# A change to a kernel

A Trainium2 kernel in Tile for eight cores. Each change is traced through the code before it is run; then its result is given, and at the end why.

## The inputs

From the reference program:

~~~python
kernel_name = 'mk_cond_seq_d1_seqx_r2_beb6f3'
def setup_float32(seed: int=0):
    np.random.seed(seed)
    _w = jnp.asarray
    def _rec_inputs():
        import jax
        import jax.numpy as jnp
        _rk = jax.random.key(0)
        x = 1.648e-05 + 1 * jax.random.normal(jax.random.fold_in(_rk, 1), (2, 2048, 576), jnp.float32)
        _lenS = 2048 - jax.random.randint(jax.random.fold_in(_rk, 7), (2,), 0, max(1, 2048 // 4) + 1, jnp.int32)
        _lenS2 = 2048 - jax.random.randint(jax.random.fold_in(_rk, 8), (2,), 0, max(1, 2048 // 4) + 1, jnp.int32)
        cond_1152 = 0.00914911 + 1.00357 * jax.random.normal(jax.random.fold_in(_rk, 11), (2, 576), jnp.float32)
        return (x, cond_1152)
    x, cond_1152 = _rec_inputs()
    def _L0_cond_setup():
        import jax, jax.numpy as jnp
        import numpy as np
        HID = 576
        HEADS = 16
        HD = HID // HEADS
        MLP = int(HID * 4.0)
        def _ln(x, eps, gamma=None, beta=None):
            mu = jnp.mean(x, axis=-1, keepdims=True)
            var = jnp.mean(jnp.square(x - mu), axis=-1, keepdims=True)
            y = (x - mu) / jnp.sqrt(var + eps)
            if gamma is not None:
                y = y * gamma + beta
            return y
        key = jax.random.key(0)
        ks = jax.random.split(key, 12)
        B, N, C = (8, 512, HID)
        s = lambda k, *sh: jax.random.normal(k, sh, dtype=jnp.float32) * 0.02
        return {'x': jax.random.normal(ks[0], (B, N, C), dtype=jnp.float32), 'c': jax.random.normal(ks[1], (B, C), dtype=jnp.float32), 'w_qkv': s(ks[2], C, 3 * C), 'b_qkv': jnp.zeros((3 * C,), jnp.float32), 'w_proj': s(ks[3], C, C), 'b_proj': jnp.zeros((C,), jnp.float32), 'qn_g': jnp.ones((HD,), jnp.float32), 'qn_b': jnp.zeros((HD,), jnp.float32), 'kn_g': jnp.ones((HD,), jnp.float32), 'kn_b': jnp.zeros((HD,), jnp.float32), 'w1': s(ks[4], C, MLP), 'b1': jnp.zeros((MLP,), jnp.float32), 'w2': s(ks[5], MLP, C), 'b2': jnp.zeros((C,), jnp.float32), 'w_ada': s(ks[6], C, 6 * C), 'b_ada': jnp.zeros((6 * C,), jnp.float32)}
    _L0_cond_all = _L0_cond_setup()
    _L0_cond_in = {k: v for k, v in _L0_cond_all.items() if k in ('w_qkv', 'b_qkv', 'w_proj', 'b_proj', 'qn_g', 'qn_b', 'kn_g', 'kn_b', 'w1', 'b1', 'w2', 'b2', 'w_ada', 'b_ada')}
    del _L0_cond_all
    return {'x': x, 'cond_1152': cond_1152, 'L0_cond_w_qkv': _L0_cond_in['w_qkv'], 'L0_cond_b_qkv': _L0_cond_in['b_qkv'], 'L0_cond_w_proj': _L0_cond_in['w_proj'], 'L0_cond_b_proj': _L0_cond_in['b_proj'], 'L0_cond_qn_g': _L0_cond_in['qn_g'], 'L0_cond_qn_b': _L0_cond_in['qn_b'], 'L0_cond_kn_g': _L0_cond_in['kn_g'], 'L0_cond_kn_b': _L0_cond_in['kn_b'], 'L0_cond_w1': _L0_cond_in['w1'], 'L0_cond_b1': _L0_cond_in['b1'], 'L0_cond_w2': _L0_cond_in['w2'], 'L0_cond_b2': _L0_cond_in['b2'], 'L0_cond_w_ada': _L0_cond_in['w_ada'], 'L0_cond_b_ada': _L0_cond_in['b_ada']}
def setup_inputs():
    return {k: jnp.asarray(v).astype(jnp.bfloat16) for k, v in setup_float32(0).items()}
~~~

## The kernel

This version passes the check below.

~~~python
import numpy as np
import ml_dtypes
import concourse.bass as bass
import concourse.tile as tile
from concourse import mybir
BF = mybir.dt.bfloat16
F32 = mybir.dt.float32
ALU = mybir.AluOpType
ACTF = mybir.ActivationFunctionType
AX = mybir.AxisListType
ET = mybir.EngineType
PSUM = bass.MemoryType.PSUM
GROUPS = [list(range(8))]
C = 576
NT = 16
NCH = 4
CH = 512
NH = 18
SLACK = 400
LIMIT = 40.0
def input_shard_spec():
    cores = ("core_a", "core_b", "hbm")
    return {
        "x": (None, cores, None),
        "L0_cond_w_ada": (None, cores),
        "L0_cond_b_ada": (cores,),
    }
def kernel(tc, ins, outs):
    nc = tc.nc
    x, out = ins["x"], outs[0]
    cond = ins["cond_1152"]
    w_qkv, b_qkv = ins["L0_cond_w_qkv"], ins["L0_cond_b_qkv"]
    w_proj, b_proj = ins["L0_cond_w_proj"], ins["L0_cond_b_proj"]
    qn_g, qn_b, kn_g = ins["L0_cond_qn_g"], ins["L0_cond_qn_b"], ins["L0_cond_kn_g"]
    w1, b1 = ins["L0_cond_w1"], ins["L0_cond_b1"]
    w2, b2 = ins["L0_cond_w2"], ins["L0_cond_b2"]
    w_ada, b_ada = ins["L0_cond_w_ada"], ins["L0_cond_b_ada"]
    bf = ml_dtypes.bfloat16
    cm = np.zeros((128, 384), np.float32)
    cm[:, 0:128] = np.eye(128)
    cm[36, 128:192] = 1
    cm[100, 192:256] = 1
    cm[0, 256:320] = 1
    cm[1, 320:384] = 1
    d_cm = nc.inline_tensor(cm.astype(bf), name="c_mats")
    own_np = np.zeros((8, 2, 1), np.float32)
    for r in range(8):
        own_np[r, r % 2, 0] = 1
    d_own = nc.inline_tensor(own_np.astype(bf), name="c_own")
    with (
        tc.tile_pool(name="const", bufs=1) as cst,
        tc.tile_pool(name="bigp", bufs=2) as bigp,
        tc.tile_pool(name="work", bufs=2) as wk,
        tc.tile_pool(name="small", bufs=4) as sm,
        tc.tile_pool(name="pp", bufs=6) as pp,
        tc.tile_pool(name="post", bufs=1) as po,
        tc.tile_pool(name="ps_s", bufs=2, space=PSUM) as ps_s,
        tc.tile_pool(name="ps_o", bufs=1, space=PSUM) as ps_o,
        tc.tile_pool(name="ps_g", bufs=2, space=PSUM) as ps_g,
    ):
        def gtile(shape, dt=F32):
            return ps_g.tile(shape, dt, name="g", tag="g")
        def otile(i, shape=(128, CH), dt=F32):
            return ps_o.tile(list(shape), dt, name=f"o{i}", tag=f"o{i}")
        def stile(shape=(128, 2, CH), dt=F32):
            return ps_s.tile(list(shape), dt, name="s", tag="s")
        epsc = cst.tile([128, 4], F32, name="epsc")
        nc.vector.memset(epsc[:, 0:1], 1e-6)
        nc.vector.memset(epsc[:, 1:2], 1e-5)
        nc.vector.memset(epsc[:, 2:3], 0.0)
        nc.vector.memset(epsc[:, 3:4], 1.0)
        nc.scalar.preload_act_table_set("natural_log_exp_and_others")
        crow = cst.tile([2, 640], BF, name="crow")
        nc.vector.memset(crow[:, 576:640], 0.0)
        nc.scalar.dma_start(out=crow[:, 0:576], in_=cond[:, :])
        cmat = cst.tile([128, 384], BF, name="cmat")
        nc.sync.dma_start(out=cmat[:], in_=d_cm[:, :])
        ident, dsel, bsel = cmat[:, 0:128], cmat[:, 128:256], cmat[0:2, 256:384]
        xown = cst.tile([128, NCH, C], BF, name="xown")
        def load_x(g):
            for b in range(2):
                nc.sync.dma_start(out=xown[64 * b:64 * b + 64, 2 * g:2 * g + 2, :],
                                  in_=x[b, 128 * g:128 * g + 128, :].rearrange("(c t) n -> t c n", t=64))
        gv = cst.tile([1, 3, 128], BF, name="gv")
        nc.gpsimd.memset(gv[:, 0, :], 1.0)
        nc.gpsimd.memset(gv[:, 1, :], 6.0)
        nc.gpsimd.memset(gv[:, 2, :], 0.0)
        for i, v in enumerate((qn_g, kn_g, qn_b)):
            nc.gpsimd.dma_start(out=gv[:, i, :].rearrange("p (a d) -> p a d", a=2)[:, :, 0:36],
                                in_=v[:].unsqueeze(0).partition_broadcast(2).rearrange("a o d -> o a d"))
        load_x(0)
        wada = po.tile([128, 5, 432], BF, name="wada", tag="hT", bufs=2)
        nc.scalar.dma_start(out=wada[:, 0:4, :], in_=w_ada[0:512, :].rearrange("(k p) n -> p k n", p=128))
        nc.scalar.dma_start(out=wada[0:64, 4, :], in_=w_ada[512:576, :])
        nc.gpsimd.dma_start(out=wada[64:65, 4, :], in_=b_ada[:].unsqueeze(0))
        pid = nc.sync.partition_id()
        hg = pid // 2
        own = cst.tile([2, 1], BF, name="own")
        nc.sync.dma_start(out=own[:], in_=d_own[bass.ds(pid, 1), :, :].rearrange("o a b -> (o a) b"))
        wq = po.tile([128, 5, 432], BF, name="wq", tag="hT", bufs=2)
        gsl = bass.ds(hg, 1)
        wqs = w_qkv[0:512, :].rearrange("(k p) (j g n) -> p k g j n", p=128, j=3, g=4)
        for j in range(3):
            nc.sync.dma_start(out=wq[:, 0:4, j * 144:(j + 1) * 144],
                              in_=wqs[:, :, gsl, j, :].rearrange("p k o n -> p k (o n)"))
        nc.sync.dma_start(out=wq[0:64, 4, :].rearrange("p (j n) -> p j n", j=3),
                          in_=w_qkv[512:576, :].rearrange("p (j g n) -> p g j n", j=3, g=4)[:, gsl].rearrange("p o j n -> p (o j) n"))
        nc.sync.dma_start(out=wq[64:65, 4, :].rearrange("p (j n) -> p j n", j=3),
                          in_=b_qkv.rearrange("(j g n) -> g j n", j=3, g=4)[gsl])
        load_x(1)
        wproj = cst.tile([128, 8, C], BF, name="wproj")
        for r, q in ((32, 0), (32, 1)):
            nc.vector.memset(wproj[r:r + 32, 4 * q:4 * q + 4, :], 0.0)
        wps = w_proj.rearrange("(t a d) n -> a d t n", a=2, d=36)
        bpb = cst.tile([128, 2, C], BF, name="bpb")
        w1t = cst.tile([128, 5, 2304], BF, name="w1t")
        w2t = cst.tile([128, NH, C], BF, name="w2t")
        def late_loads():
            last = xT[NCH - 1]
            for w in (bpb[0:1, :, 0], w1t[0:1, :, 0], w2t[0:1, :, 0]):
                nc.vector.tensor_copy(out=w, in_=last[0:1, 0, 0, 0:1].to_broadcast([1, w.shape[-1]]))
            nc.vector.tensor_copy(out=w1t[0:65, 4, 0:1], in_=last[0:65, 0, 0, 0:1])
            for r in (32, 96):
                nc.vector.tensor_copy(out=wproj[r:r + 4, 0, 0:1], in_=last[r:r + 4, 0, 0, 0:1])
            nc.sync.dma_start(out=bpb[:, 0, :], in_=b_proj[:].partition_broadcast(128))
            nc.sync.dma_start(out=bpb[:, 1, :], in_=b2[:].partition_broadcast(128))
            for a in range(2):
                nc.sync.dma_start(out=wproj[64 * a:64 * a + 36, :, :], in_=wps[a])
            nc.sync.dma_start(out=w1t[64:65, 4, :], in_=b1[:].unsqueeze(0))
            nc.sync.dma_start(out=w1t[0:64, 4, :], in_=w1[512:576, :])
            for k in range(4):
                nc.sync.dma_start(out=w1t[:, k, :], in_=w1[128 * k:128 * k + 128, :])
            for k in range(0, NH, 6):
                nc.sync.dma_start(out=w2t[:, k:k + 6, :], in_=w2[128 * k:128 * k + 768, :].rearrange("(k p) n -> p k n", p=128))
        halfc = cst.tile([1, 1], F32, name="halfc")
        nc.gpsimd.memset(halfc[:], 0.5)
        mhalf = cst.tile([128, 8], F32, name="mhalf")
        nc.gpsimd.memset(mhalf[:], -0.5)
        xh, knq = [], []
        for i in range(2):
            t = cst.tile([128, 640], BF, name=f"xh{i}")
            nc.gpsimd.memset(t[:, 577:640], 0.0)
            nc.gpsimd.memset(t[:, 576:577], 1.0)
            xh.append(t)
        def ln_stats(src, width):
            st = sm.tile([128, 2, 6], F32, name="st")
            h = width // 2
            for i in range(2):
                nc.vector.bn_stats(out=st[:, i, :], in_=src[:, i * h:(i + 1) * h])
            mv = sm.tile([128, 2], F32, name="mv")
            nc.vector.bn_aggr(out=mv[:], in_=st[:])
            return mv
        def spin(n):
            w = stile()
            for i in range(n):
                nc.tensor.matmul(w[:, i % 2, 0:384], lhsT=ident, rhs=cmat[:], start=True, stop=True)
        KT = cst.tile([128, 2, 2048], BF, name="KT")
        V = cst.tile([128, NT, 4, 64], BF, name="V")
        nc.gpsimd.memset(V[:, :, :, 37:64], 0.0)
        nc.gpsimd.memset(V[:, :, :, 36:37], 1.0)
        kq = cst.tile([128, 4, 8, 64], BF, name="kq")
        nc.gpsimd.memset(kq[:, :, :, 37:64], 0.0)
        nc.gpsimd.memset(kq[:, :, 4:8, 36:37], 1.0)
        mine = cst.tile([2, 432], BF, name="mine")
        every = cst.tile([2, 8, 432], BF, name="every")
        ev = every[:].rearrange("p r f -> p (r f)")
        xT = [cst.tile([128, 5, 8, 64], BF, name=f"xT{c}") for c in range(NCH)]
        lnr = {}
        def ln_s(c):
            lnr[c] = ln_stats(xown[:, c, :], C), sm.tile([128, 2], F32, name="rs")
        def ln_a(c):
            mv, rs = lnr[c]
            nc.scalar.activation(rs[:, 0:1], mv[:, 1:2], ACTF.Ln, bias=epsc[:, 0:1])
            nc.scalar.activation(rs[:, 1:2], rs[:, 0:1], ACTF.Exp, scale=-0.5)
        def ln_b(c):
            mv, rs = lnr[c]
            nc.vector.tensor_scalar(xh[c % 2][:, 0:C], xown[:, c, :], mv[:, 0:1], rs[:, 1:2], ALU.subtract, ALU.mult)
        xsrc = {}
        def ln_tr(c):
            tp = otile(c % 2, (128, 5, 128), BF)
            for k in range(5):
                nc.tensor.transpose(tp[:, k, :], xh[c % 2][:, k * 128:(k + 1) * 128], ident)
            return tp
        def ln_ev(c, tp, n):
            xs = bigp.tile([128, 4, 2, 5, 64], BF, name="big", tag="big")
            for h in range(n):
                nc.scalar.copy(out=xs[:, h], in_=tp[:].rearrange("p k (b t) -> p b k t", b=2))
            xsrc[c] = xs
        def ln_rep(c, n):
            flat = xsrc[c][:].rearrange("p h b k t -> p h (b k t)")
            src = flat[:, 0:2, :] if n == 2 else flat[:, 0:1, :].to_broadcast([128, 3, 640])
            (nc.vector if n == 2 else nc.gpsimd).tensor_copy(out=flat[:, n:4, :], in_=src)
        def send_x(cc, c):
            cc.remote_dma_broadcast_einops(xT[c][:], xsrc[c][:].rearrange("p h b k t -> p (h b) k t"),
                                           remote_sem=cc.sems[c], rearrange="R p S k t -> S p k R t")
            cc.wait_inc(cc.sems[c], 16, acquire=[xT[c][:]])
        QTs = {}
        def new_qt(c):
            QTs[c] = cst.tile([128, 2, CH], BF, name=f"QT{c}")
        flag = cst.tile([1, 1], mybir.dt.int32, name="flag")
        ws = cst.tile([128, 5, 432], BF, name="ws")
        def tok(t):
            return xT[t // 4][:].rearrange("p k r t -> p k (r t)")[:, :, (t % 4) * 128:(t % 4) * 128 + 128]
        def proj_part(m, t, lo, n, ks):
            xt = tok(t)
            for k in ks:
                r = 128 if k < 4 else 65
                nc.tensor.matmul(m, lhsT=xt[0:r, k, :], rhs=ws[0:r, k, lo:lo + n], start=k == 0, stop=k == 4)
        def tr(tp, slot, lo):
            for pr in range(2):
                nc.tensor.transpose(tp[:, pr, :], slot[:, lo + 2 * pr:lo + 2 * pr + 2, :].rearrange("p a b -> p (a b)"), ident)
        with (
            tc.manual_schedule(engines={ET.PE, ET.Activation, ET.DVE}),
            tc.collective(replica_groups=GROUPS, shared_outs=[every[:]] + [r[:] for r in xT], sems=5) as cc,
        ):
            ct_ps = gtile([128, 5, 2], BF)
            for k in range(5):
                nc.tensor.transpose(ct_ps[:, k, :], crow[:, k * 128:(k + 1) * 128], ident[0:2, 0:2])
            spin(10)
            cneg = cst.tile([128, 10], F32, name="cneg")
            ctf = ct_ps[:].rearrange("p a b -> p (a b)")
            ce = cst.tile([128, 10], F32, name="ce")
            nc.vector.tensor_scalar(cneg[:], ctf, -1.0, 80.0, ALU.mult, ALU.min)
            nc.scalar.activation(ce[:], cneg[:], ACTF.Exp)
            nc.scalar.activation(cneg[:], ce[:], ACTF.Ln, bias=epsc[:, 3:4])
            nc.scalar.activation(ce[:], cneg[:], ACTF.Exp, scale=-1.0)
            siluT = cst.tile([128, 5, 2], BF, name="siluT")
            nc.vector.tensor_tensor(siluT[:].rearrange("p a b -> p (a b)"), ctf, ce[:], ALU.mult)
            nc.vector.memset(siluT[64:65, 4, :], 1.0)
            nc.vector.memset(wproj[96:128, 0:4, :], 0.0)
            mod_ps = gtile([2, 432])
            for k in range(5):
                n = 128 if k < 4 else 65
                nc.tensor.matmul(mod_ps[:], lhsT=siluT[0:n, k, :], rhs=wada[0:n, k, :], start=k == 0, stop=k == 4)
            ln_s(0)
            ln_a(0)
            ln_s(1)
            ln_a(1)
            ln_b(0)
            gain = cst.tile([128, 4], F32, name="gain")
            gg = cst.tile([1, 2, 36], F32, name="gg")
            gst = cst.tile([1, 4], F32, name="gst")
            gb16 = cst.tile([1, 128], BF, name="gb16")
            negm = cst.tile([128, 1], BF, name="negm")
            nc.gpsimd.tensor_tensor(gg[:, 0, :], gv[:, 0, 0:36], gv[:, 1, 0:36], ALU.mult)
            nc.gpsimd.tensor_tensor(gg[:, 1, :], gv[:, 2, 0:36], gv[:, 1, 0:36], ALU.mult)
            nc.gpsimd.tensor_tensor(gg[:, 1, :], gg[:, 1, :], gg[:, 1, :], ALU.mult)
            nc.scalar.copy(out=mine[:], in_=mod_ps[:])
            cc.remote_dma_broadcast_einops(every[:], mine[:], remote_sem=cc.sems[4], repeat="R p f -> S p R f")
            cc.wait_inc(cc.sems[4], 16, acquire=[every[:]])
            tp0 = ln_tr(0)
            xs0 = bigp.tile([128, 4, 2, 5, 64], BF, name="big", tag="big")
            xsrc[0] = xs0
            t0 = tp0[:].rearrange("p k (b t) -> p b k t", b=2)
            nc.scalar.copy(out=xs0[:, 0], in_=t0)
            nc.vector.tensor_copy(out=xs0[:, 1], in_=t0)
            ln_rep(0, 2)
            send_x(cc, 0)
            spin(14)
            wsum = cst.tile([128, 5, 8], F32, name="wsum")
            wv4 = wq[:, :, 0:288].rearrange("p k (h d) -> p k h d", d=36)
            def means(lo, hi, r):
                nc.vector.tensor_reduce(wsum[0:r, lo:hi], wv4[0:r, lo:hi], axis=AX.X, op=ALU.add)
                nc.vector.tensor_scalar_mul(wsum[0:r, lo:hi], wsum[0:r, lo:hi], 1.0 / 36.0)
            def centre(eng, k):
                r = 128 if k < 4 else 65
                eng.tensor_tensor(wv4[0:r, k], wv4[0:r, k],
                                  wsum[0:r, k, :].unsqueeze(2).to_broadcast([r, 8, 36]), ALU.subtract)
            means(0, 2, 128)
            centre(nc.gpsimd, 0)
            centre(nc.gpsimd, 1)
            means(2, 4, 128)
            centre(nc.gpsimd, 2)
            centre(nc.vector, 3)
            means(4, 5, 65)
            centre(nc.vector, 4)
            mc_ps = gtile([128, 10])
            for j in (1, 0):
                for k in range(5):
                    lo = j * C + k * 128
                    nc.tensor.matmul(mc_ps[:, j * 5 + k:j * 5 + k + 1], lhsT=ev[:, lo:lo + 128], rhs=own[:],
                                     start=True, stop=True)
            spin(3)
            shT = cst.tile([128, 5], BF, name="shT")
            sc1 = cst.tile([128, 5], F32, name="sc1")
            nc.vector.tensor_copy(out=shT[:], in_=mc_ps[:, 0:5])
            nc.vector.memset(shT[64:65, 4:5], 1.0)
            nc.vector.tensor_scalar_add(sc1[:], mc_ps[:, 5:10], 1.0)
            cst_ps = gtile([128, 432])
            for k in (0, 1, 3, 4, 2):
                n = 128 if k < 4 else 65
                nc.tensor.matmul(cst_ps[64:65, :], lhsT=shT[0:n, k:k + 1], rhs=wq[0:n, k, :], start=k == 0, stop=k == 2)
            for k in (0, 3, 1, 4, 2):
                n = 128 if k < 4 else 64
                if k in (1, 3):
                    nc.scalar.activation(ws[0:n, k, :], wq[0:n, k, :], ACTF.Copy, scale=sc1[0:n, k:k + 1])
                else:
                    nc.vector.tensor_scalar_mul(ws[0:n, k, :], wq[0:n, k, :], sc1[0:n, k:k + 1])
            nc.vector.tensor_copy(out=ws[64:65, 4, :], in_=cst_ps[64:65, :])
            ln_b(1)
            ln_s(2)
            ln_a(2)
            spin(2)
            g_ps = gtile([128, 4])
            for i in range(3):
                nc.tensor.matmul(g_ps[:, i:i + 1], lhsT=gv[:, i, :], rhs=gv[:, 0, 40:41], start=True, stop=True)
            nc.vector.tensor_reduce(gst[:, 0:1], gg[:, 0, :], axis=AX.X, op=ALU.max, apply_absolute_value=True)
            nc.vector.tensor_reduce(gst[:, 1:2], gg[:, 1, :], axis=AX.X, op=ALU.add)
            nc.gpsimd.tensor_tensor(gst[:, 2:3], gst[:, 1:2], halfc[:], ALU.pow)
            nc.vector.tensor_copy(out=gain[:, 2:4], in_=g_ps[:, 1:3])
            nc.vector.tensor_scalar(gain[:, 0:1], g_ps[:, 0:1], gain[:, 2:3], 1.0 / 6.0, ALU.mult, ALU.mult)
            nc.vector.tensor_scalar(gain[:, 1:2], gain[:, 3:4], gain[:, 2:3], 1.0 / 6.0, ALU.mult, ALU.mult)
            nc.vector.tensor_scalar(gst[:, 3:4], gst[:, 0:1], -6.0, gst[:, 2:3], ALU.mult, ALU.subtract)
            nc.gpsimd.tensor_scalar(flag[:], gst[:, 3:4], -LIMIT, None, ALU.is_le)
            nc.vector.tensor_copy(out=gb16[:], in_=gst[:, 3:4].to_broadcast([1, 128]))
            ln_b(2)
            ln_s(3)
            sps = [stile((128, 2, 512)) for u in range(2)]
            for t in range(4):
                proj_part(sps[t // 2][:, t % 2, 0:288], t, 0, 288, range(5))
                if t == 1:
                    tp1 = ln_tr(1)
            mb_ps = gtile([128, 1])
            nc.tensor.matmul(mb_ps[:], lhsT=gb16[:], rhs=gv[:, 0, 40:41], start=True, stop=True)
            nc.vector.tensor_copy(out=negm[:], in_=mb_ps[:])
            nc.vector.tensor_copy(out=kq[:, :, 0:4, 36:37], in_=negm[:].unsqueeze(1).unsqueeze(1).to_broadcast([128, 4, 4, 1]))
            vps = []
            for u in range(2):
                vps.append(gtile([128, 2, 144]))
                for i in range(2):
                    proj_part(vps[u][:, i, :], 2 * u + i, 288, 144, range(5))
            tp2 = ln_tr(2)
            new_qt(0)
            ss, sq = [], []
            for u in range(2):
                sq.append(wk.tile([128, 2, 288], BF, name="hsq"))
                ss.append(sm.tile([128, 2, 16], F32, name="hss"))
                nc.scalar.activation(sq[u][:], sps[u][:, :, 0:288], ACTF.Square)
                if u == 0:
                    ln_ev(1, tp1, 1)
                    ln_rep(1, 1)
                    send_x(cc, 1)
                nc.vector.tensor_reduce(ss[u][:, 0, :], sq[u][:].rearrange("p i (h d) -> p (i h) d", d=36), axis=AX.X, op=ALU.add)
            ln_a(3)
            ln_b(3)
            tp3 = ln_tr(3)
            for u in range(2):
                nc.scalar.activation(ss[u][:, 1, :], ss[u][:, 0, :], ACTF.Ln, bias=epsc[:, 1:2], scale=1.0 / 36.0)
                nc.scalar.activation(ss[u][:, 0, :], ss[u][:, 1, :], ACTF.Exp, scale=-0.5)
                nc.scalar.copy(out=V[:, 2 * u:2 * u + 2, :, 0:36], in_=vps[u][:].rearrange("p i (h d) -> p i h d", d=36))
            for u in range(2):
                nc.vector.tensor_tensor(kq[:, 2 * u:2 * u + 2, :, 0:36],
                                        sps[u][:, :, 0:288].rearrange("p i (h d) -> p i h d", d=36),
                                        ss[u][:, 0, :].rearrange("p (i h) -> p i h", i=2).unsqueeze(3).to_broadcast([128, 2, 8, 36]),
                                        ALU.mult)
            for u in range(2):
                tq = stile((128, 2, 256), BF)
                tk = gtile([128, 2, 256], BF)
                for i in range(2):
                    tr(tq[:, :, 128 * i:128 * i + 128], kq[:, 2 * u + i], 0)
                for i in range(2):
                    tr(tk[:, :, 128 * i:128 * i + 128], kq[:, 2 * u + i], 4)
                qd = QTs[0][:, :, 256 * u:256 * u + 256]
                if u == 0:
                    nc.scalar.activation(qd, tq[:], ACTF.Identity, bias=gain[:, 1:2], scale=gain[:, 0:1])
                else:
                    nc.vector.tensor_scalar(qd, tq[:], gain[:, 0:1], gain[:, 1:2], ALU.mult, ALU.add)
                nc.vector.tensor_copy(out=KT[:, :, 256 * u:256 * u + 256], in_=tk[:])
            ln_ev(2, tp2, 1)
            ln_rep(2, 1)
            send_x(cc, 2)
            ln_ev(3, tp3, 1)
            ln_rep(3, 1)
            send_x(cc, 3)
            nc.vector.memset(wproj[96:128, 4:8, :], 0.0)
        def evac_k(t, tp):
            nc.vector.tensor_copy(out=KT[:, :, t * 128:(t + 1) * 128], in_=tp)
        def evac_q(t, tp):
            j = t % 4
            nc.vector.tensor_scalar(QTs[t // 4][:, :, j * 128:(j + 1) * 128], tp, gain[:, 0:1], gain[:, 1:2],
                                    ALU.mult, ALU.add)
        def norm_pool(sb, dst, n):
            sq = wk.tile([128, n, 36], BF, name="sq")
            nc.vector.tensor_tensor(sq[:], sb, sb, ALU.mult)
            ss = sm.tile([128, 2, n], F32, name="ss")
            nc.vector.tensor_reduce(ss[:, 0, :], sq[:], axis=AX.X, op=ALU.add)
            nc.vector.tensor_scalar(ss[:, 0, :], ss[:, 0, :], 1.0 / 36.0, 1e-5, ALU.mult, ALU.add)
            nc.gpsimd.tensor_tensor(ss[:, 1, :], ss[:, 0, :], mhalf[:, 0:n], ALU.pow)
            nc.gpsimd.tensor_tensor(dst[:, :, 0:36], sb, ss[:, 1, :].unsqueeze(2).to_broadcast([128, n, 36]), ALU.mult)
        def qkv_chain(lo, hi):
            done, rstd = {}, {}
            rows = {}
            for t in range(lo, hi + 3):
                if t < hi:
                    if t % 4 == 0:
                        new_qt(t // 4)
                    m = gtile([128, 432])
                    proj_part(m[:], t, 0, 432, range(0, 3))
                    yield 630, 0, OPEN
                    proj_part(m[:], t, 0, 432, range(3, 5))
                    sb = wk.tile([128, 8, 36], BF, name="qks", bufs=4)
                    nc.vector.tensor_copy(out=sb[:].rearrange("p a b -> p (a b)"), in_=m[:, 0:288])
                    sq = wk.tile([128, 8, 36], BF, name="sq")
                    nc.vector.tensor_tensor(sq[:], sb[:], sb[:], ALU.mult)
                    ss = sm.tile([128, 2, 8], F32, name="ss")
                    nc.vector.tensor_reduce(ss[:, 0, :], sq[:], axis=AX.X, op=ALU.add)
                    nc.vector.tensor_copy(out=V[:, t, :, 0:36], in_=m[:, 288:432].rearrange("p (h d) -> p h d", d=36))
                    rows[t] = sb, ss
                    done[t] = yield 420, 0, None
                u = t - 2
                if lo <= u < hi:
                    yield 0, done[u] + 2300, None
                    sb, ss = rows[u]
                    nc.scalar.activation(ss[:, 1, :], ss[:, 0, :], ACTF.Ln, bias=epsc[:, 1:2], scale=1.0 / 36.0)
                    nc.scalar.activation(ss[:, 0, :], ss[:, 1, :], ACTF.Exp, scale=-0.5)
                    bg.act_busy(350)
                    rstd[u] = bg.act
                    nc.gpsimd.tensor_tensor(kq[:, u % 4, :, 0:36], sb[:],
                                            ss[:, 0, :].unsqueeze(2).to_broadcast([128, 8, 36]), ALU.mult)
                u = t - 3
                if lo <= u < hi:
                    yield 0, rstd[u] + 1200, None
                    tp = gtile([128, 4, 128], BF)
                    tr(tp[:, 0:2], kq[:, u % 4], 4)
                    tr(tp[:, 2:4], kq[:, u % 4], 0)
                    evac_k(u, tp[:, 0:2])
                    evac_q(u, tp[:, 2:4])
                    yield 260, 0, ("kv", u)
                yield 0, 0, None
        def att_s(c, pr, k):
            s = stile()
            qt = QTs[c]
            for h in range(2):
                for a in range(2):
                    nc.tensor.matmul(s[64 * h:64 * h + 64, a, :],
                                     lhsT=KT[64 * a:64 * a + 64, pr, k * 128 + 64 * h:k * 128 + 64 * h + 64],
                                     rhs=qt[64 * a:64 * a + 64, pr, :], start=True, stop=True)
            p = pp.tile([128, 2, CH], BF, name="p")
            nc.scalar.activation(p[:], s[:], ACTF.Exp)
            return p
        def att_pv(o, pr, k, p, first, last):
            for h in range(2):
                for a in range(2):
                    nc.tensor.matmul(o[h][64 * a:64 * a + 64, :], lhsT=V[64 * h:64 * h + 64, k, 2 * pr + a, :],
                                     rhs=p[64 * h:64 * h + 64, a, :], start=first, stop=last, skip_group_check=True)
        oacc = [po.tile([128, CH], F32, name=f"oacc{i}") for i in range(2)]
        def flush(o, pr, first, last):
            acc = oacc[pr]
            if first:
                nc.vector.tensor_copy(out=acc[:], in_=o[0][:])
            else:
                nc.vector.tensor_tensor(acc[:], acc[:], o[0][:], ALU.add)
            if not last:
                nc.vector.tensor_tensor(acc[:], acc[:], o[1][:], ALU.add)
                return None
            ob = po.tile([128, CH], BF, name="ob", bufs=2)
            nc.vector.tensor_tensor(ob[:], acc[:], o[1][:], ALU.add)
            return ob
        def now():
            return bg.pe
        def end_gen(ob, pr, asrc, c):
            den = gtile([128, 4, 2])
            for q in range(4):
                nc.tensor.matmul(den[:, q, :], lhsT=ob[:, 128 * q:128 * q + 128], rhs=dsel[:, 0:128:64], start=True, stop=True)
            rec = sm.tile([128, 4, 2], F32, name="rec")
            nc.vector.reciprocal(rec[:], den)
            rb = po.tile([128, 4, 2, 64], BF, name="rb", bufs=2)
            eng = nc.vector if c == NCH - 1 and pr == 1 else nc.gpsimd
            eng.tensor_copy(out=rb[:], in_=rec[:].unsqueeze(3).to_broadcast([128, 4, 2, 64]))
            yield 250, now() + 1800, None
            bc = gtile([128, 512])
            for q in range(4):
                nc.tensor.matmul(bc[:, 128 * q:128 * q + 128], lhsT=rb[:, q].rearrange("p a d -> p (a d)"),
                                 rhs=ident, start=True, stop=True)
            for h in range(2):
                sl = slice(256 * h, 256 * h + 256)
                nc.vector.tensor_tensor(asrc[:, 4 * h:4 * h + 4, pr, :], ob[:, sl].rearrange("p (j t) -> p j t", t=64),
                                        bc[:, sl].rearrange("p (j t) -> p j t", t=64), ALU.mult)
            yield 260, 0, None
            if pr == 1:
                bg.add(a2a_gen(c, asrc), 0)
                if c < NCH - 1:
                    bg.add(post(c), 4500, chain="P")
        G = {}
        def mod_gen():
            for name, idx, add1 in (("g1", 2, 0), ("sh2", 3, 0), ("sc2", 4, 1), ("g2", 5, 0)):
                g = cst.tile([128, C], BF, name=name)
                for h in range(2):
                    m = gtile([128, 288])
                    nc.tensor.matmul(m[:], lhsT=bsel, rhs=ev[:, idx * C + h * 288:idx * C + (h + 1) * 288], start=True, stop=True)
                    if add1:
                        nc.vector.tensor_scalar_add(g[:, h * 288:(h + 1) * 288], m[:], 1.0)
                    else:
                        nc.vector.tensor_copy(out=g[:, h * 288:(h + 1) * 288], in_=m[:])
                    yield 150, now() + 900, None
                G[name] = g
            nc.gpsimd.tensor_tensor(bpb[:, 0, :], bpb[:, 0, :], G["g1"][:], ALU.mult)
            nc.gpsimd.tensor_tensor(bpb[:, 1, :], bpb[:, 1, :], G["g2"][:], ALU.mult)
            yield 0, now() + 0, None
        recvs = {}
        def a2a_gen(c, asrc):
            recv = po.tile([128, 2, 8, 64], BF, name="recv", bufs=2)
            with tc.collective(replica_groups=GROUPS, shared_outs=[recv[:]], sems=1) as cc:
                cc.remote_dma_broadcast_einops(recv[:], asrc[:], remote_sem=cc.sems[0], rearrange="R p S a t -> S p a R t")
                cc.wait_inc(cc.sems[0], 16, acquire=[recv[:]])
            recvs[c] = recv
            yield 0, 0, ("a2a", c)
        def post(c, tail=False):
            recv = recvs[c]
            x1 = po.tile([128, C], F32, name="x1", bufs=2)
            nc.gpsimd.tensor_tensor(x1[:], xown[:, c, :], bpb[:, 0, :], ALU.add)
            for h in range(2):
                sl = slice(h * 288, (h + 1) * 288)
                m = otile(h, (128, 288)) if tail else gtile([128, 288])
                i = 0
                for r in range(4):
                    for pr in range(2):
                        nc.tensor.matmul(m[:], lhsT=recv[:, pr, 2 * r:2 * r + 2, :].rearrange("p b t -> p (b t)"),
                                         rhs=wproj[:, r * 2 + pr, sl], start=i == 0, stop=i == 7)
                        i += 1
                    if r < 3:
                        yield 280, 0, OPEN
                y = wk.tile([128, 288], F32, name="y")
                nc.vector.tensor_tensor(y[:], m[:], G["g1"][:, sl], ALU.mult)
                nc.vector.tensor_tensor(x1[:, sl], y[:], x1[:, sl], ALU.add)
                yield 280, 0, None
            mv = ln_stats(x1, C)
            rs = sm.tile([128, 2], F32, name="rs2")
            xn = wk.tile([128, C], BF, name="xn")
            if tail:
                nc.scalar.activation(rs[:, 0:1], mv[:, 1:2], ACTF.Ln, bias=epsc[:, 0:1])
                nc.scalar.activation(rs[:, 1:2], rs[:, 0:1], ACTF.Exp, scale=-0.5)
            else:
                nc.gpsimd.tensor_scalar_add(rs[:, 0:1], mv[:, 1:2], 1e-6)
                nc.gpsimd.tensor_tensor(rs[:, 1:2], rs[:, 0:1], mhalf[:, 0:1], ALU.pow)
            nc.vector.scalar_tensor_tensor(xn[:], x1[:], mv[:, 0:1], G["sc2"][:], ALU.subtract, ALU.mult)
            xp = xh[c % 2]
            nc.vector.scalar_tensor_tensor(xp[:, 0:C], xn[:], rs[:, 1:2], G["sh2"][:], ALU.mult, ALU.add)
            nc.gpsimd.tensor_tensor(x1[:], x1[:], bpb[:, 1, :], ALU.add)
            yield 0, now() + (3800 if tail else 4800), None
            x2T = po.tile([128, 5, 128], BF, name="x2T", bufs=2)
            tp = gtile([128, 5, 128], BF)
            for k in range(5):
                nc.tensor.transpose(tp[:, k, :], xp[:, k * 128:(k + 1) * 128], ident)
            nc.vector.tensor_copy(out=x2T[:], in_=tp[:])
            yield 300, now() + 900, None
            def w1_mm(dst, g):
                for k in range(5):
                    r = 128 if k < 4 else 65
                    nc.tensor.matmul(dst, lhsT=w1t[0:r, k, g * 128:(g + 1) * 128], rhs=x2T[0:r, k, :],
                                     start=k == 0, stop=k == 4)
            hT = po.tile([128, NH, 128], BF, name="hT", tag="hT", bufs=2)
            if tail:
                for lo in range(0, NH, 8):
                    hi = min(lo + 8, NH)
                    sp = stile((128, 8, 128))
                    for g in range(lo, hi):
                        w1_mm(sp[:, g - lo, :], g)
                    nc.scalar.activation(hT[:, lo:hi, :], sp[:, 0:hi - lo, :], ACTF.Gelu)
                    yield 0, now() + 0, None
            else:
                hpre = hT
                for g in range(0, NH, 3):
                    m = gtile([128, 3, 128])
                    for i in range(3):
                        w1_mm(m[:, i, :], g + i)
                        if i < 2:
                            yield 310, 0, OPEN
                    nc.vector.tensor_copy(out=hpre[:, g:g + 3, :], in_=m[:])
                    yield 310, 0, None
                yield 0, now() + (700 if bg.last else 1800), None
                nc.scalar.activation(hT[:], hpre[:], ACTF.Gelu)
                nc.scalar.preload_act_table_set("natural_log_exp_and_others")
                bg.act_busy(4600)
                yield 0, now() + (2200 if bg.last else 3600), None
            ot = po.tile([128, C], BF, name="ot", bufs=2)
            gath = bigp.tile([128, 2, 8, 288], BF, name="big", tag="big")
            ov = out.rearrange("b (r c t) (h n) -> b c h t r n", r=8, c=NCH, h=2)
            def gather(h, n):
                g = gath[:, h:h + n]
                src = ot[:, h * 288:(h + n) * 288].rearrange("p (h f) -> p h f", h=n)
                with tc.collective(replica_groups=GROUPS, shared_outs=[g], sems=1) as cc:
                    for i in range(n):
                        cc.remote_dma_broadcast_einops(g[:, i], src[:, i], remote_sem=cc.sems[0], repeat="R p f -> S p R f")
                    cc.wait_inc(cc.sems[0], 16 * n, acquire=[g])
                for i in range(h, h + n):
                    for b in range(2):
                        nc.sync.dma_start(out=ov[b, c, i], in_=gath[64 * b:64 * b + 64, i])
            for h in range(2):
                sl = slice(h * 288, (h + 1) * 288)
                m = otile(h, (128, 288)) if tail else gtile([128, 288])
                for k in range(NH):
                    nc.tensor.matmul(m[:], lhsT=hT[:, k, :], rhs=w2t[:, k, sl], start=k == 0, stop=k == NH - 1)
                    if k % 2 == 1 and k < NH - 1:
                        yield 280, 0, OPEN
                y = wk.tile([128, 288], F32, name="y")
                nc.vector.tensor_tensor(y[:], m[:], G["g2"][:, sl], ALU.mult)
                nc.vector.tensor_tensor(ot[:, sl], y[:], x1[:, sl], ALU.add)
                if tail:
                    gather(h, 1)
                yield 280, 0, None
            if not tail:
                gather(0, 2)
            yield 0, now() + 0, None
        T_S, T_EXP, T_MODE, T_SEM = 265, 905, 108, 180
        OPEN = "open"
        class Bg:
            def __init__(self):
                self.q = []
                self.pe = self.act = self.s_free = 0.0
                self.ends = [0.0, 0.0]
                self.mode = 64
                self.last = False
                self.marks = set()
            def add(self, gen, delay=0, front=False, chain=None):
                e = [gen, self.pe + delay, None, chain, False]
                self.q.insert(0, e) if front else self.q.append(e)
            def heads(self):
                seen = []
                held = any(e[4] for e in self.q)
                for e in self.q:
                    if e[3] is None or seen.count(e[3]) < (2 if e[3] == "P" else 1):
                        if e[4] or not held or e[3] in (None, "E", "T"):
                            yield e
                    seen.append(e[3])
            def act_busy(self, t):
                self.act = max(self.act, self.pe) + t
            def attn(self, start):
                if self.mode != 64:
                    self.pe += T_MODE
                    self.mode = 64
                self.pe = max(self.pe, start) + T_S
            def one(self, e):
                before = self.pe
                try:
                    cost, ready, mark = e[0].send(e[2])
                except StopIteration:
                    self.q.remove(e)
                    return
                if cost:
                    if self.mode != 128:
                        self.pe += T_MODE
                        self.mode = 128
                    self.pe += cost
                e[1] = max(ready, 0)
                e[2] = self.pe
                e[4] = mark == OPEN
                if mark:
                    self.marks.add(mark)
            def fill(self, limit):
                while True:
                    e = next((e for e in self.heads() if e[1] <= self.pe + 50), None)
                    if e is None or self.pe + 280 + (T_MODE if self.mode == 64 else 0) > limit:
                        return
                    self.one(e)
            def toward(self, mark):
                while mark not in self.marks:
                    e = next((e for e in self.heads() if e[1] <= self.pe + 50), None)
                    if e is None:
                        return
                    self.one(e)
            def until(self, mark):
                while mark not in self.marks:
                    e = next((e for e in self.heads() if e[1] <= self.pe + 50), None)
                    if e is None:
                        e = min(self.heads(), key=lambda e: e[1])
                        self.pe = max(self.pe, e[1])
                    self.one(e)
            def drain(self):
                while self.q:
                    e = next((e for e in self.heads() if e[1] <= self.pe + 50), None)
                    if e is None:
                        e = min(self.heads(), key=lambda e: e[1])
                        n = int((e[1] - self.pe - 400) / 200)
                        if n > 0:
                            spin(n)
                        self.pe = max(self.pe, e[1])
                    self.one(e)
        bg = None
        def attend(redo):
            nonlocal bg
            bg = Bg()
            with tc.manual_schedule(engines={ET.PE, ET.Activation}):
                if not redo:
                    bg.add(qkv_chain(4, NT), chain="A")
                    bg.add(mod_gen(), chain="A")
                for t in range(NT if redo else 4):
                    bg.marks.add(("kv", t))
                pend = []
                flush_at = [0.0]
                def pv_ready():
                    o, pr, k, p, first, last, done, e = pend[0]
                    return max(e + T_SEM, flush_at[0] if first else 0)
                def pv_one():
                    if pend[0][4]:
                        pend[0][0].extend([otile(0), otile(1)])
                    start = pv_ready()
                    o, pr, k, p, first, last, done, e = pend.pop(0)
                    att_pv(o, pr, k, p, first, last)
                    bg.attn(start)
                    if last:
                        flush_at[0] = bg.pe + 1900
                        done()
                step = 0
                for c in range(NCH):
                    asrc = po.tile([128, 8, 2, 64], BF, name="asrc", bufs=2)
                    segs = [(pr, 4 * i, 4 * i + 4) for i in range(4) for pr in range(2)] if c == 0 else [(0, 0, 16), (1, 0, 16)]
                    for pr, lo, hi in segs:
                        o = []
                        for k in range(lo, hi):
                            bg.until(("kv", k))
                            bg.attn(bg.ends[-2] + T_SEM)
                            p = att_s(c, pr, k)
                            bg.act = max(bg.act, bg.pe + T_SEM) + T_EXP
                            bg.ends.append(bg.act)
                            def done(o=o, pr=pr, lo=lo, hi=hi, c=c, asrc=asrc):
                                ob = flush(o, pr, lo == 0, hi == NT)
                                if ob is not None:
                                    bg.add(end_gen(ob, pr, asrc, c), 1900, front=True, chain="E")
                            pend.append((o, pr, k, p, k == lo, k == hi - 1, done, bg.act))
                            if c == 0 and not redo:
                                bg.toward(("kv", min(NT - 1, 4 + step // 2)))
                            step += 1
                            for _ in range(2):
                                if len(pend) >= 5 or (len(pend) >= 3 and pv_ready() <= bg.pe + 300):
                                    pv_one()
                            if k % 2:
                                bg.fill(bg.act - T_SEM - T_S - T_MODE + SLACK)
                while pend:
                    pv_one()
                bg.last = True
                bg.until(("a2a", NCH - 1))
                bg.add(post(NCH - 1, tail=True), 4200, front=True, chain="T")
                bg.drain()
        def true_max():
            keep = cst.tile([128, 1], F32, name="keep")
            nc.vector.tensor_tensor(keep[:], dsel[:, 0:1], dsel[:, 64:65], ALU.add)
            nc.vector.tensor_scalar(keep[:], keep[:], -1.0, 1.0, ALU.mult, ALU.add)
            for c in range(NCH):
                nc.vector.memset(kq[:, :, 0:4, 0:36], 0.0)
                for j in range(4):
                    sl = slice(128 * j, 128 * j + 128)
                    mx = sm.tile([128, 2, 4], F32, name="mx")
                    for h in range(4):
                        pr, r = h // 2, slice(64 * (h % 2), 64 * (h % 2) + 64)
                        for i in range(2):
                            s = stile()
                            for e in range(2):
                                lo = 1024 * i + 512 * e
                                nc.tensor.matmul(s[:, e, :], lhsT=QTs[c][r, pr, sl], rhs=KT[r, pr, lo:lo + 512],
                                                 start=True, stop=True)
                            nc.vector.tensor_reduce(mx[:, i, h:h + 1], s[:], axis=AX.XY, op=ALU.max)
                    nc.vector.tensor_tensor(mx[:, 0, :], mx[:, 0, :], mx[:, 1, :], ALU.max)
                    nc.vector.tensor_scalar(kq[:, j, 0:4, 36], mx[:, 0, :], -1.0, negm[:], ALU.mult, ALU.add)
                    tp = gtile([128, 2, 128], BF)
                    tr(tp, kq[:, j], 0)
                    nc.vector.scalar_tensor_tensor(QTs[c][:, :, sl], QTs[c][:, :, sl], keep[:], tp[:], ALU.mult, ALU.add)
        late_loads()
        attend(False)
        unsafe = nc.values_load(flag[0:1, 0:1])
        with tc.If(unsafe > 0):
            true_max()
            attend(True)
~~~

## The check

Each version is built for the chip and then run in the instruction-level simulator with its race detector on. The run must end, and the outputs must be finite and agree with the reference within bounds. A version can fail by a data race, a semaphore race, a deadlock, NaN or inf, wrong values, a read of memory that it has not written, or a refusal by the build. The simulator fills memory that was never written with NaN and refuses most reads of bytes that still belong to an earlier tile. Tile gives a tile its slot at its first write; tiles of one tag take their slots in the order in which the code first writes them, while other ready work may be reordered; a deadlock over slots is found when the kernel is built.

## Change 1, to the kernel above

~~~diff
--- before.py
+++ after.py
@@ -100,13 +100,16 @@
         wq = po.tile([128, 5, 432], BF, name="wq", tag="hT", bufs=2)
         gsl = bass.ds(hg, 1)
         wqs = w_qkv[0:512, :].rearrange("(k p) (j g n) -> p k g j n", p=128, j=3, g=4)
-        for j in range(3):
+        def load_wq(j):
             nc.sync.dma_start(out=wq[:, 0:4, j * 144:(j + 1) * 144],
                               in_=wqs[:, :, gsl, j, :].rearrange("p k o n -> p k (o n)"))
+        load_wq(0)
+        load_wq(1)
         nc.sync.dma_start(out=wq[0:64, 4, :].rearrange("p (j n) -> p j n", j=3),
                           in_=w_qkv[512:576, :].rearrange("p (j g n) -> p g j n", j=3, g=4)[:, gsl].rearrange("p o j n -> p (o j) n"))
         nc.sync.dma_start(out=wq[64:65, 4, :].rearrange("p (j n) -> p j n", j=3),
                           in_=b_qkv.rearrange("(j g n) -> g j n", j=3, g=4)[gsl])
+        load_wq(2)
         load_x(1)
         wproj = cst.tile([128, 8, C], BF, name="wproj")
         for r, q in ((32, 0), (32, 1)):
@@ -249,14 +252,6 @@
             cc.remote_dma_broadcast_einops(every[:], mine[:], remote_sem=cc.sems[4], repeat="R p f -> S p R f")
             cc.wait_inc(cc.sems[4], 16, acquire=[every[:]])
             tp0 = ln_tr(0)
-            xs0 = bigp.tile([128, 4, 2, 5, 64], BF, name="big", tag="big")
-            xsrc[0] = xs0
-            t0 = tp0[:].rearrange("p k (b t) -> p b k t", b=2)
-            nc.scalar.copy(out=xs0[:, 0], in_=t0)
-            nc.vector.tensor_copy(out=xs0[:, 1], in_=t0)
-            ln_rep(0, 2)
-            send_x(cc, 0)
-            spin(14)
             wsum = cst.tile([128, 5, 8], F32, name="wsum")
             wv4 = wq[:, :, 0:288].rearrange("p k (h d) -> p k h d", d=36)
             def means(lo, hi, r):
@@ -269,18 +264,27 @@
             means(0, 2, 128)
             centre(nc.gpsimd, 0)
             centre(nc.gpsimd, 1)
+            xs0 = bigp.tile([128, 4, 2, 5, 64], BF, name="big", tag="big")
+            xsrc[0] = xs0
+            t0 = tp0[:].rearrange("p k (b t) -> p b k t", b=2)
+            nc.vector.tensor_copy(out=xs0[:, 0], in_=t0)
+            nc.scalar.copy(out=xs0[:, 3], in_=xs0[:, 0])
+            nc.vector.tensor_copy(out=xs0[:, 1:3].rearrange("p h b k t -> p h (b k t)"),
+                                  in_=xs0[:, 0].rearrange("p b k t -> p (b k t)").unsqueeze(1).to_broadcast([128, 2, 640]))
+            send_x(cc, 0)
             means(2, 4, 128)
             centre(nc.gpsimd, 2)
             centre(nc.vector, 3)
             means(4, 5, 65)
             centre(nc.vector, 4)
+            spin(14)
             mc_ps = gtile([128, 10])
             for j in (1, 0):
                 for k in range(5):
                     lo = j * C + k * 128
                     nc.tensor.matmul(mc_ps[:, j * 5 + k:j * 5 + k + 1], lhsT=ev[:, lo:lo + 128], rhs=own[:],
                                      start=True, stop=True)
-            spin(3)
+            spin(6)
             shT = cst.tile([128, 5], BF, name="shT")
             sc1 = cst.tile([128, 5], F32, name="sc1")
             nc.vector.tensor_copy(out=shT[:], in_=mc_ps[:, 0:5])
@@ -299,8 +303,6 @@
             nc.vector.tensor_copy(out=ws[64:65, 4, :], in_=cst_ps[64:65, :])
             ln_b(1)
             ln_s(2)
-            ln_a(2)
-            spin(2)
             g_ps = gtile([128, 4])
             for i in range(3):
                 nc.tensor.matmul(g_ps[:, i:i + 1], lhsT=gv[:, i, :], rhs=gv[:, 0, 40:41], start=True, stop=True)
@@ -313,8 +315,6 @@
             nc.vector.tensor_scalar(gst[:, 3:4], gst[:, 0:1], -6.0, gst[:, 2:3], ALU.mult, ALU.subtract)
             nc.gpsimd.tensor_scalar(flag[:], gst[:, 3:4], -LIMIT, None, ALU.is_le)
             nc.vector.tensor_copy(out=gb16[:], in_=gst[:, 3:4].to_broadcast([1, 128]))
-            ln_b(2)
-            ln_s(3)
             sps = [stile((128, 2, 512)) for u in range(2)]
             for t in range(4):
                 proj_part(sps[t // 2][:, t % 2, 0:288], t, 0, 288, range(5))
@@ -329,7 +329,6 @@
                 vps.append(gtile([128, 2, 144]))
                 for i in range(2):
                     proj_part(vps[u][:, i, :], 2 * u + i, 288, 144, range(5))
-            tp2 = ln_tr(2)
             new_qt(0)
             ss, sq = [], []
             for u in range(2):
@@ -337,10 +336,15 @@
                 ss.append(sm.tile([128, 2, 16], F32, name="hss"))
                 nc.scalar.activation(sq[u][:], sps[u][:, :, 0:288], ACTF.Square)
                 if u == 0:
+                    ln_a(2)
                     ln_ev(1, tp1, 1)
                     ln_rep(1, 1)
                     send_x(cc, 1)
                 nc.vector.tensor_reduce(ss[u][:, 0, :], sq[u][:].rearrange("p i (h d) -> p (i h) d", d=36), axis=AX.X, op=ALU.add)
+                if u == 0:
+                    ln_b(2)
+                    ln_s(3)
+            tp2 = ln_tr(2)
             ln_a(3)
             ln_b(3)
             tp3 = ln_tr(3)
@@ -372,7 +376,7 @@
             ln_ev(3, tp3, 1)
             ln_rep(3, 1)
             send_x(cc, 3)
-            nc.vector.memset(wproj[96:128, 4:8, :], 0.0)
+            nc.gpsimd.memset(wproj[96:128, 4:8, :], 0.0)
         def evac_k(t, tp):
             nc.vector.tensor_copy(out=KT[:, :, t * 128:(t + 1) * 128], in_=tp)
         def evac_q(t, tp):
@@ -614,7 +618,8 @@
                 self.marks = set()
             def add(self, gen, delay=0, front=False, chain=None):
                 e = [gen, self.pe + delay, None, chain, False]
-                self.q.insert(0, e) if front else self.q.append(e)
+                at = sum(q[3] == "E" for q in self.q) if front else len(self.q)
+                self.q.insert(at, e)
             def heads(self):
                 seen = []
                 held = any(e[4] for e in self.q)
@@ -653,8 +658,9 @@
                     if e is None or self.pe + 280 + (T_MODE if self.mode == 64 else 0) > limit:
                         return
                     self.one(e)
-            def toward(self, mark):
-                while mark not in self.marks:
+            def toward(self, mark, budget=1100):
+                stop = self.pe + budget
+                while mark not in self.marks and self.pe < stop:
                     e = next((e for e in self.heads() if e[1] <= self.pe + 50), None)
                     if e is None:
                         return
~~~

### Trace

**Step 1. Hunks in order.**
- `load_wq(j)`: the three `wq` column loads become calls, with `load_wq(2)` issued after the row 512–576 and bias loads.
- The `xs0` block (tag "big") moves behind `centre(nc.gpsimd, 1)`. DVE copies block 0 from PSUM, ACT fills block 3, DVE fills blocks 1:3. `ln_rep(0, 2)` goes; `send_x(cc, 0)` moves along.
- `spin(14)` moves before `mc_ps`; `spin(3)` becomes `spin(6)`; `spin(2)` goes. These use tag "s".
- `ln_a(2)`, `ln_b(2)`, `ln_s(3)` and `tp2 = ln_tr(2)` (bank tag "o0") move into or behind the Square loop.
- The memset of `wproj[96:128, 4:8]` moves from DVE to GpSimd.
- `Bg.add(front=True)` inserts behind the existing "E" entries.
- `toward` gains a budget of 1100.

**Step 2. `wq` loads.** Columns are still j·144 to j·144+144 for j = 0, 1, 2, so 0:432 of k 0:4 is covered; row block 4 is loaded separately over 65 rows. `means` reads 0:288, and `cst_ps` and `ws` read 0:432. All are traced after the last load, so Tile's waits cover them. The "hT" order remains `wada`, `wq`, then `hT`.

**Step 3. Is every byte of `xs0` written before the send?** The tile is [128, 4, 2, 5, 64]. Block 0 comes from `t0`, which is `tp0` viewed [128, 2, 5, 64]. Block 3 is `nc.scalar.copy(out=xs0[:, 3], in_=xs0[:, 0])`. Blocks 1 and 2 come from a [128, 2, 640] broadcast of 640 contiguous elements, and 2·5·64 = 640. Four blocks are written, then `send_x(cc, 0)` reads all four. PSUM is read by one bf16 operand on DVE, which is legal; the other copies are SBUF to SBUF. The same-engine read of block 0 by DVE is a tracked dependency, which matters because the Trainium skill's Vector page says the pipeline drain alone does not make it safe. Nothing is unwritten.

**Step 4. Can the manual orders of PE, ACT and DVE form a cycle around `xs0`?** DVE runs `means(0, 2, 128)` first, needing only the `wq` DMA. It then reads `tp0`, whose transposes sit on PE after `mod_ps` and need `ln_b(0)`, which is earlier on DVE. ACT's copy comes after `mine` and waits for DVE. PE's next item is `spin(14)`, then `mc_ps`, which waits for `every`; that receive depends on `mine`, earlier on ACT. No engine waits on something behind itself.

**Step 5. The "s" and "g" tags.** Each spin tile is written and released by PE alone, so two slots suffice. `sps` takes two slots after them. The "g" first-write order is unchanged: `mod_ps`, `mc_ps`, `cst_ps`, `g_ps`, `mb_ps`, `vps[0]`, `vps[1]`, then `tk`. `vps[0]` needs `g_ps` read by the gain copies, and `vps[1]` needs `mb_ps` read by `negm`; neither reader moved behind a PE consumer.

**Step 6. The moved LN of chunks 2 and 3.** ACT order: Square 0, `ln_a(2)`, `ln_ev(1)`, Square 1, `ln_a(3)`. DVE order: reduce 0, `ln_b(2)`, `ln_s(3)`, reduce 1, `ln_b(3)`. PE order: the four projections with `ln_tr(1)` after t = 1, `mb_ps`, V projections, `ln_tr(2)`, `ln_tr(3)`, then the q/k transposes.
- `ln_a(2)` needs `ln_s(2)`, still placed after `ln_b(1)`: `lnr[2]` exists.
- `ln_tr(2)` needs `ln_b(2)`, hence `ln_a(2)` and Square 0, which needs `sps[0]`, earlier on PE.
- "o0" was freed by the DVE read of `tp0`. "o1" for `tp3` needs `ln_ev(1)`, ahead of Square 1.
- `ln_b(2)` overwrites `xh[0]` after `tp0` was transposed; `ln_b(3)` overwrites `xh[1]` after `tp1`.

The chain runs forward throughout. The "mv" and "rs" tags take four tiles in four slots, first written in the order 0 to 3.

**Step 7. Sends.** The order is still `every`, then chunks 0, 1, 2, 3, each with its own semaphore. "big" has two slots: chunk 2 waits for send 0, chunk 3 for send 1. Nothing was removed from the waits.

**Step 8. GpSimd memset against `late_loads`.** It writes rows 96:128 of blocks 4:8. Then `nc.sync.dma_start(out=wproj[64 * a:64 * a + 36, :, :], ...)` with a = 1 writes rows 64:100 of all blocks. That DMA is traced later, so Tile orders the overlap. The target is SBUF, legal for GpSimd. Rows 100:128 remain zero.

**Step 9. Queue order.** Entries with "E" sit at the front, since every other non-front entry is appended, and "T" arrives once the last `end_gen` has ended. `heads` yields one "E" at a time, now the oldest. Thus pr 0 writes `asrc` before pr 1 adds `a2a_gen`, as needed. `ob` has two buffers; the oldest is released first, which suits the slot order.

**Step 10. Does the `toward` budget break `until`?** `until(("kv", k))` still forces each K tile before `att_s` uses it: k = 4 at step 8, 8 at step 16, 12 at 24, 15 at 27. A stop in the OPEN state holds one "g" slot, with "E" using the other; `fill` could already stop there.

**Step 11. Could `post(0)` be traced before `mod_gen` scales `bpb`?** That would leave a wrong bias or a missing `G` entry. `mod_gen` follows `qkv_chain` in chain "A" and needs nine sends, about one per odd step. The old target reaches kv 15 at step 22. Under the budget, step 0 projects tile 4 and part of 5, step 1 finishes about 5 and 6, and the chain then makes a tile in roughly 1.5 steps against a demand of one in two. It catches up near step 20, so kv 15 falls around 22 to 24. Nine fills end near step 39 to 41. The last c = 0 segment ends at step 31; its PV lag, 1900, the den and bc steps (1800 apart) and 4500 put `post(0)` near step 45. The margin is a few fills: an estimate, not a proof.

**Step 12. Weighing.** No certain fault was found. The riskiest new access is the broadcast of `xs0[:, 0]` ahead of the send, closed by the tracked copies filling blocks 1:3 and 3. The residual doubt is the timing-dependent trace order of step 11. The forecast is a pass.

Verdict before the run: it passes the check (chance of passing: 80 in 100).

### Result

The version passed the check.

## Why change 1 passed

A near version read memory that it had not written, or went out of bounds:

~~~text
concourse.bass_interp.WorkerFailure: Worker process crashed during simulation: 1 (exit code 1), 2 (exit code 1)
Worker 1 raised RuntimeError: Attempt to read data for sbuf tensor asrc_508 (id: 67) accessed memory that's partially uninitialized
(The other workers' errors are in this exception's `raised`, and on stderr.)
~~~

From that version to this one:

~~~diff
--- before.py
+++ after.py
@@ -619,5 +619,6 @@
             def add(self, gen, delay=0, front=False, chain=None):
                 e = [gen, self.pe + delay, None, chain, False]
-                self.q.insert(0, e) if front else self.q.append(e)
+                at = sum(q[3] == "E" for q in self.q) if front else len(self.q)
+                self.q.insert(at, e)
             def heads(self):
                 seen = []
~~~

The deciding rule comes from the code: `heads` offers only the first queued entry of chain "E", and the `end_gen` of pair 1 queues `a2a_gen`, which sends all of `asrc`. Each `end_gen` writes only `asrc[:, 4 * h:4 * h + 4, pr, :]`, so pair 0 must finish first.

The near version still had `self.q.insert(0, e) if front`. If pair 1's `end_gen` was added before pair 0's had run its first step, it went in front and hid pair 0's until it had ended and queued the send. Pair 0's then ran its first step, and during the 1800 wait after that step `a2a_gen` could trace the send with the pr 0 half unwritten, which fits "sbuf tensor asrc_508 ... partially uninitialized". The message names no chunk. Chunk 0 is likely, because there the two last segments are only four `k` steps apart, against sixteen later, while each `end_gen` waits 1900 and then 1800.

Here `at = sum(q[3] == "E" for q in self.q)` places the newer entry behind the older, so pair 0 writes first whatever the clock model says.

The passing kernel also inserted at 0. It was protected only by modelled timing: nothing in its queue kept pair 0 ahead of pair 1. Likely the new `toward` budget moved that timing; that hunk alone was not run.

On a chip. No chip run of this version is shown, and a pass in the simulator leaves that open.

The trace in hindsight. Step 9 decided it: it found that `heads` offers one "E" at a time and that the insertion makes it the oldest, so `asrc` is whole before the send. Step 12 ranked the `xs0` send as riskiest instead, though the near run broke at `asrc`.

Step 11 is false at "step 0 projects tile 4 and part of 5": 108 + 630 + 420 = 1158 passes the 1100 budget, so step 0 projects tile 4 alone. Step 1 has the same budget and the same three costs, and its `fill` limit is already passed, so it projects tile 5 alone: "step 1 finishes about 5 and 6" is false too. Step 5's "g" list starts at `mod_ps`; `ct_ps` comes first.

Step 11's catch-up and margin were a guess. The pass settles that `post(0)` found its `G` entries, not how wide the margin is.

To carry over. When a change alters the pacing of generators that a build-time scheduler interleaves, check that two entries of one chain writing halves of one buffer keep their order through the queue itself and not through modelled time.
